# A change to a kernel

A Trainium2 kernel in raw Bass. Each change is traced through the code before it is run; then its result is given, and at the end why.

## The inputs

From the reference program:

~~~python
kernel_name = 'mk_decoder_preln_d1_seqx_r8_63ef2a'
~~~

The reference program's inputs, by name, type and shape:

~~~text
x: float32 [16, 256, 128]
ctx_1024: float32 [16, 64, 128]
mask_1x1xSxS2_ik0: int32 [1, 1, 256, 64]
L0_attn_ln_g: float32 [128]
L0_attn_ln_b: float32 [128]
L0_attn_W_in: float32 [512, 128]
L0_attn_W_x: float32 [96, 256]
L0_attn_W_dt: float32 [256, 64]
L0_attn_b_dt: float32 [256]
L0_attn_W_out: float32 [128, 256]
L0_attn_conv_w: float32 [256, 1, 4]
L0_attn_conv_b: float32 [256]
L0_attn_A_log: float32 [256, 16]
L0_attn_D_param: float32 [256]
L0_attn_alpha: float32 [1]
L0_xattn_w_q: float32 [128, 128]
L0_xattn_b_q: float32 [128]
L0_xattn_w_k: float32 [128, 128]
L0_xattn_b_k: float32 [128]
L0_xattn_w_v: float32 [128, 128]
L0_xattn_b_v: float32 [128]
L0_xattn_w_o: float32 [128, 128]
L0_xattn_b_o: float32 [128]
L0_ffn_W1: float32 [8, 128, 512]
L0_ffn_b1: float32 [8, 512]
L0_ffn_W2: float32 [8, 512, 128]
L0_ffn_b2: float32 [8, 128]
L0_ffn_Wg: float32 [128, 8]
L0_ffn_bg: float32 [8]
~~~

## The kernel

This version passes the check below. Parts that the changes do not touch are left out, as marked.

~~~python
import concourse.bass as bass
from concourse import mybir
from contextlib import ExitStack
ALU = mybir.AluOpType
ACT = mybir.ActivationFunctionType
BF16 = mybir.dt.bfloat16
F32 = mybir.dt.float32
I32 = mybir.dt.int32
U32 = mybir.dt.uint32
AX = mybir.AxisListType
P = 128
BATCH, SEQ, D = 16, 256, 128
DI, NST, DTR, TAPS = 256, 16, 64, 4
KEYS, HEADS, HD = 64, 16, 8
EXPERTS, HID = 8, 512
NB = 2
TOK = NB * SEQ
ROUNDS = BATCH // NB
DT = DI // P
NC = 4
CHUNKS = NB * NST // NC
STEPS = CHUNKS * DT
RING = 4
LAG = 2
# ... lines 25 to 29 left out
HC = HID // P
# ... lines 31 to 33 left out
class Marks:
    def __init__(self, sem, names):
        self.sem, self.names = sem, names.split()
    def at(self, name, r):
        return r * len(self.names) + self.names.index(name) + 1
    def all(self, r):
        return (r + 1) * len(self.names)
def decoder(nc, x, ctx_in, mask, ln_g, ln_b, W_in, W_x, W_dt, b_dt, W_out, conv_w, conv_b, A_log, D_param,
            alpha, w_q, b_q, w_k, b_k, w_v, b_v, w_o, b_o, W1, b1, W2, b2, Wg, bg,
            c_ident, c_center, c_mean, c_pick, c_pickmax, c_blk, c_iota, out):
    with ExitStack() as es:
        def sb(name, shape, dt=F32):
# ... lines 46 to 50 left out
        ident = sb("ident", [P, P])
        identb = sb("identb", [P, P], BF16)
        center = sb("center", [P, P])
        mean = sb("mean", [P, P])
# ... lines 55 to 60 left out
        E = sb("E", [P, NB, HP, SEQ])
        spare = E[:, :, :, :].rearrange("p b g s -> p (b g s)")
# ... lines 63 to 78 left out
        b1T = sb("b1T", [P, EXPERTS * HC])
# ... lines 80 to 93 left out
        onerow = sb("onerow", [1, P])
# ... lines 95 to 97 left out
        mask_i = sb("mask_i", [P, QT, KEYS], I32)
        keep = sb("keep", [P, QT, KEYS])
        kany = sb("kany", [P, QT])
        kanyb = borrow(P, QT * P).rearrange("p (t m) -> p t m", t=QT)
# ... lines 102 to 108 stand in the diff
        xin = sb("xin", [P, TOK // P, D])
        xT = sb("xT", [P, TOK])
        sq = sb("sq", [P, TOK])
        rstd = sb("rstd", [P, TOK])
        xn = sb("xn", [P, TOK])
# ... lines 114 to 117 left out
        dtr = sb("dtr", [DTR, TOK])
        S = sb("S", [96, 2, TOK], BF16)
# ... lines 120 to 130 left out
        yd = sb("yd", [P, DT, SEQ])
# ... lines 132 to 141 left out
        sqt = sb("sqt", [P, TOK])
        xq = sqt
        rstdt = sb("rstdt", [P, TOK])
# ... lines 145 to 148 left out
        rden = rstdt
        oT = sb("oT", [P, TOK])
        x2o = sb("x2o", [P, TOK])
# ... lines 152 to 157 stand in the diff
        lmax = sb("lmax", [P, TOK // P])
        lsum = sb("lsum", [P, TOK // P])
        top = sb("top", [P, TOK // P, 8])
        topi = sb("topi", [P, TOK // P, 8], U32)
        topf = sb("topf", [P, TOK // P, 2])
        gap = sb("gap", [P, TOK // P])
# ... lines 164 to 170 stand in the diff
        Y = ps("Y", [P, DT, SEQ])
        M = [ps("M0", [P, 512]), ps("M1", [P, 512])]
# ... lines 173 to 178 stand in the diff
        s_tc = sem("s_tc")
        s_pre = sem("s_pre")
        s_prea = sem("s_prea")
        s_pres = sem("s_pres")
        s_w1 = sem("s_w1")
        s_w2 = sem("s_w2")
        s_x = sem("s_x")
        s_c = sem("s_c")
        Ap = Marks(sem("Ap"), "tr cen1 var1 cen2 var2 cv0 cv1 rs0 rs1 wx wbc dt0 dt1")
        Aa = Marks(sem("Aa"), "xT sq1 ln1 rs1 sq2 ln2 rs2 h0 xh0 xh1 sr0 sr1 dtr S1 S2 az0 ea0 L0 S3 az1 ea1 L1")
        Av = Marks(sem("Av"), "xn h0a r1 zp0 r2 zp1")
        Ag = Marks(sem("Ag"), "xr dt0 dx0 dt1 dx1")
# ... lines 191 to 197 left out
        s_yd = sem("s_yd")
# ... lines 199 to 201 left out
        Tp = Marks(sem("Tp"), "ctr cen kv var q s0 s1 s2 s3 m st00 st01 st10 st11 o wo")
        Ta = Marks(sem("Ta"), "cT cT2 sq KT v ln rs m e00 e01 e10 e11 ld rd")
        Tv = Marks(sem("Tv"), "xq q mx0 mx1 mx2 mx3 ma mb mc md me n x2")
        Tg = Marks(sem("Tg"), "kb0 kb1")
        Fp = Marks(sem("Fp"), "cen var g x2 wT b2")
        Fa = Marks(sem("Fa"), "sq ln rs e ge wT")
        s_h = sem("s_h")
        s_hr = sem("s_hr")
        s_o = sem("s_o")
        s_ac = sem("s_ac")
        Fv = Marks(sem("Fv"), "xf mx sb x2 pe0 rs pr " + " ".join(f"{w}{t}" for w in "ti" for t in range(TOK // P))
                   + " tf gap gs w0 w1 h0 h1 g0 g1 wsel b2")
        s_x2 = sem("s_x2")
        s_x2in = [sem(f"s_x2in{q}") for q in range(2)]
        s_out = [sem(f"s_out{q}") for q in range(2)]
        xd = x.rearrange("b s d -> (b s) d")
        od = out.rearrange("b s d -> (b s) d")
# ... lines 219 to 249 left out
        def rounds(eng, body, drain):
            body(0, 0, ln=True, nxt=True, prev=False, tail=False)
            body(1, 1, ln=True, nxt=True, prev=True, tail=False)
            with eng.Fori(2, ROUNDS - 2, 2) as r:
                body(r, 0, ln=True, nxt=True, prev=True, tail=True)
# ... lines 255 to 266 stand in the diff
            body(ROUNDS - 1, 1, nxt=False)
        NTT = TOK // P
        TRIO = ((0, 1), (4, 5)), ((2, 3), (6, 7))
        def later(r, i=0, first=1):
            return not isinstance(r, int) or r > 0 or i >= first
# ... lines 272 to 274 left out
        def _(sp):
            for dst, src in loads:
                sp.dma_start(dst, src, allow_slow_non_contiguous=True).then_inc(s_w, 16)
            def load_x(r):
                if not isinstance(r, int) or r:
                    sp.wait_ge(Ap.sem, Ap.at("tr", r - 1))
                sp.dma_start(xin[:, :, :], xd[bass.ds(r * TOK, TOK), :].rearrange("(n p) d -> p n d", p=P)).then_inc(s_x, 16)
            def load_c(r):
                if not isinstance(r, int) or r:
                    sp.wait_ge(Tp.sem, Tp.at("ctr", r - 1))
                sp.dma_start(cin[:, :], cd[bass.ds(r * NB * KEYS, NB * KEYS), :]).then_inc(s_c, 16)
# ... lines 286 to 291 stand in the diff
            load_x(1)
            load_x(2)
            load_x(3)
            load_c(1)
            with sp.Fori(4, ROUNDS) as r:
                load_c(r - 2)
                store_x2(r - 4)
# ... lines 299 to 327 stand in the diff
                sp.wait_ge(s_out[q], 8 * ROUNDS)
        @block.tensor
        def _(pe):
            def mm(o, l, r_, start=True, stop=True, **kw):
                return pe.matmul(o, l, r_, start=start, stop=stop, **kw)
            pe.wait_ge(s_w, WALL)
            pe.wait_ge(s_pre, 1 + DT * TAPS)
            for i, (src, _, rows, cols) in enumerate(turns):
                if i >= 2:
                    pe.wait_ge(s_tc, i - 1)
                pe.transpose(T[i % 2][0:cols, 0:rows], src, ident[0:rows, 0:rows]).then_inc(s_tr, 1)
# ... lines 339 to 344 left out
            def turn_x(r):
                pe.wait_ge(s_x, 16 * (r + 1))
                if later(r):
                    pe.wait_ge(Av.sem, Av.all(r - 1))
                for t in range(NTT):
                    m = pe.transpose(M[1][:, t * P:(t + 1) * P], xin[:, t, :], ident[:, :])
                m.then_inc(Ap.sem, 1)
            def center_x(r, n):
                if n == 1:
                    pe.wait_ge(Aa.sem, Aa.at("xT", r))
                    mm(M[0][:, :], center[:, :], xT[:, :]).then_inc(Ap.sem, 1)
                else:
                    pe.wait_ge(Av.sem, Av.at("xn", r))
                    mm(M[0][:, :], center[:, :], xn[:, :]).then_inc(Ap.sem, 1)
# ... lines 359 to 382 left out
                    pe.wait_ge(Aa.sem, Aa.at("dtr", r))
# ... lines 384 to 406 left out
            def mixer_out(r):
                pe.wait_ge(s_gy, 4 * (r + 1))
                for d in range(DT):
                    m = mm(T[0][:, :], woutT[:, d, :], gy[:, d, :], start=d == 0, stop=d == DT - 1)
                m.then_inc(s_wo, 1)
# ... lines 412 to 414 left out
                    pe.wait_ge(Tv.sem, Tv.at("x2", r - 1))
# ... lines 416 to 430 left out
            def queries(r):
                pe.wait_ge(Tv.sem, Tv.at("xq", r))
                mm(T[1][:, :], attT[:, 0, :], xq[:, :]).then_inc(Tp.sem, 1)
# ... lines 434 to 444 left out
            def turn_max(r):
                pe.wait_ge(Tv.sem, Tv.at("me", r))
                for i in range(NB * QT):
                    m = pe.transpose(Tb[0:96, i * P:(i + 1) * P], nm[:, i, :, :], identb[:, :])
                m.then_inc(Tp.sem, 1)
            def scores_t(r, b, g):
# ... lines 451 to 463 left out
                m.then_inc(Tp.sem, 1)
            def values(r):
                pe.wait_ge(Ta.sem, Ta.at("e11", r))
                for b in range(NB):
                    for p in range(2):
                        for to, w in ((T[0], Vg[:, b, :, :]), (T[1], None)):
                            for j in range(P // GW):
                                hp = 2 * j + p
                                m = mm(to[j * GW:(j + 1) * GW, b * SEQ:(b + 1) * SEQ], ones[:, p, :] if w is None else w[:, hp, :],
                                       E[:, b, hp, :], start=p == 0, stop=p == 1, skip_group_check=True)
                m.then_inc(Tp.sem, 1)
# ... lines 475 to 480 stand in the diff
                        scores_t(r - 2, 1, k)
                    if k == 2:
                        values(r - 2)
                    if k == 4:
                        att_out(r - 2)
# ... lines 486 to 519 left out
                if ln:
                    if k == 12:
                        turn_x(r + 2)
                    if k == 13:
                        center_x(r + 2, 1)
                    if k == 14:
# ... lines 526 to 531 stand in the diff
                variance_x(0, n)
            conv(0, 0)
            conv(0, 1)
# ... lines 535 to 546 left out
            def sums(r, q, k, prev):
                if k >= LAG and (not isinstance(r, int) or r < ROUNDS):
                    sum_states(r, q, k - LAG)
                elif k < LAG and prev:
                    sum_states(r - 1, 1 - q, k - LAG + STEPS)
            def body(r, q, ln, nxt, prev, tail):
                for k in range(STEPS):
                    if k < LAG or k % (STEPS // NB) != LAG:
                        sums(r, q, k, prev)
                        slot(r, q, k, ln, nxt, prev, tail)
                    else:
                        slot(r, q, k, ln, nxt, prev, tail)
                        sums(r, q, k, prev)
                    if k + 4 < STEPS:
# ... lines 561 to 620 stand in the diff
                        up(r, q, e + 1)
                    if nxt:
                        route_pe(r + 1, 1 - q, e)
# ... lines 624 to 628 left out
        def _(act):
            A = act.activation
            act.preload_act_table_set(EXP_LN)
            act.wait_ge(s_w, WALL)
            A(Aneg[:, :, :], alog[:, :, :], ACT.Exp).then_inc(s_prea, 1)
            for i, (src, dst, rows, cols) in enumerate(turns):
                act.wait_ge(s_tr, i + 1)
                v = T[i % 2][0:cols, 0:rows]
                if isinstance(dst, int):
                    A(wdtrT[:, dst, :], v[:, 0:DTR], ACT.Copy)
                    A(wbcT[:, dst, :, :], v[:, DTR:96].unsqueeze(1).to_broadcast([P, 3, 2 * NST]), ACT.Copy).then_inc(s_tc, 1)
                else:
                    A(dst, v, ACT.Copy).then_inc(s_tc, 1)
            def square(producer, name, r, mk, bank, to):
                act.wait_ge(producer.sem, producer.at(name, r))
                A(to[:, :], bank, ACT.Square).then_inc(mk.sem, 1)
            def inverse_root(producer, name, r, mk, ln, bank, to):
                act.wait_ge(producer.sem, producer.at(name, r))
                A(to[:, :], bank, ACT.Ln, bias=epsc[:, 0:1]).then_inc(mk.sem, 1)
                act.wait_ge(mk.sem, mk.at(ln, r))
                A(to[:, :], to[:, :], ACT.Exp, scale=-0.5).then_inc(mk.sem, 1)
            def copy_x(r):
                act.wait_ge(Ap.sem, Ap.at("tr", r))
                if not isinstance(r, int) or r:
                    act.wait_ge(Ag.sem, Ag.at("xr", r - 1))
# ... lines 654 to 706 left out
            def copy_c(r):
                act.wait_ge(Tp.sem, Tp.at("ctr", r))
                src = T[1][:, 0:P].rearrange("p (b k) -> p b k", b=NB)
                A(cT[:, :, :], src, ACT.Copy).then_inc(Ta.sem, 1)
# ... lines 711 to 713 left out
            def copy_kv(r):
                act.wait_ge(Tp.sem, Tp.at("kv", r))
                if not isinstance(r, int) or r:
                    act.wait_ge(Tg.sem, Tg.at("kb1", r - 1))
                A(KT[:, :, :], T[1][:, 0:P].rearrange("p (b k) -> p b k", b=NB), ACT.Identity, bias=bk[:, 0:1]).then_inc(Ta.sem, 1)
                if not isinstance(r, int) or r:
                    act.wait_ge(Tp.sem, Tp.at("o", r - 1))
# ... lines 721 to 727 left out
            def copy_max(r):
                act.wait_ge(Tp.sem, Tp.at("m", r))
                A(nmT[:, :], Tb[0:96, 0:NB * SEQ], ACT.Copy).then_inc(Ta.sem, 1)
            def exps(r, b, g):
                act.wait_ge(Tp.sem, Tp.at(f"st{b}{g}", r))
                for h in range(2):
                    hp = TRIO[g][h][0]
                    m = A(E[:, b, hp:hp + 2, :], T[h][:, :].rearrange("p (i s) -> p i s", i=2), ACT.Exp)
                m.then_inc(Ta.sem, 1)
            def weight_sums(r):
                act.wait_ge(Tp.sem, Tp.at("o", r))
# ... lines 739 to 744 stand in the diff
                        exps(r - 2, 1, k)
                    if k == 2:
                        weight_sums(r - 2)
                if prev:
# ... lines 749 to 772 left out
                if ln:
                    if k == 12:
                        copy_x(r + 2)
                    if k == 13:
                        square(Ap, "cen1", r + 2, Aa, M[0][:, :], sq)
                    if k == 14:
# ... lines 779 to 784 stand in the diff
                square(Ap, f"cen{n}", 0, Aa, M[0][:, :], sq)
                inverse_root(Ap, f"var{n}", 0, Aa, f"ln{n}", M[1][:, :], rstd)
            scan_input(0)
# ... lines 788 to 804 left out
            def body(r, q, ln, nxt, prev, tail):
                for k in range(STEPS):
                    more = k + 3 < STEPS
                    if more or nxt:
                        rr, qq, kk = (r, q, k + 3) if more else (r + 1, 1 - q, k + 3 - STEPS)
# ... lines 810 to 840 stand in the diff
                        relus(r, e + 1)
                    if nxt:
                        route_act(r + 1, 1 - q, e)
# ... lines 844 to 847 left out
        def _(pool):
            TT = pool.tensor_tensor
            def residual(r, q):
                pool.wait_ge(Av.sem, Av.at("xn", r))
                if not isinstance(r, int) or r >= 2:
                    pool.wait_ge(s_x1, r - 1)
                TT(xres[:, q, :], xT[:, :], xn[:, :], ALU.add).then_inc(Ag.sem, 1)
            def steps_x(r, q, d):
                pool.wait_ge(Aa.sem, Aa.at(f"L{d}", r))
                pool.wait_ge(Av.sem, Av.at(f"zp{d}", r))
                TT(dtm[:, q, d, :], dtm[:, q, d, :], soft[:, d, :], ALU.add).then_inc(Ag.sem, 1)
                pool.wait_ge(Ag.sem, Ag.at(f"dt{d}", r))
                TT(dtx[:, q, d, :], dtm[:, q, d, :], xh[:, q, d, :], ALU.mult).then_inc(Ag.sem, 1)
            def inputs(r, q, k):
# ... lines 862 to 864 left out
                if k < DT:
                    pool.wait_ge(Ag.sem, Ag.at(f"dx{d}", r))
                if later(r, k, RING):
                    pool.wait_ge(s_sc, r * STEPS + k - RING + 1)
                TT(u[:, k % RING, :, :], Bs[:, (k // 2) % 2, :, :],
                   dtx[:, q, d, b * SEQ:(b + 1) * SEQ].unsqueeze(1).to_broadcast([P, NC, SEQ]), ALU.mult).then_inc(s_u, 1)
            def gate(r, q, b):
                for d in range(DT):
# ... lines 873 to 875 left out
                    TT(gy[:, d, b * SEQ:(b + 1) * SEQ], yd[:, d, :], sres[:, q, d, b * SEQ:(b + 1) * SEQ], ALU.mult).then_inc(s_gy, 1)
            def key_blocks(r, b):
                pool.wait_ge(Ta.sem, Ta.at("KT", r))
                TT(Kbd[:, b, :, :], KT[:, b, :].unsqueeze(1).to_broadcast([P, HEADS, KEYS]),
                   blk[:, :].unsqueeze(2).to_broadcast([P, HEADS, KEYS]), ALU.mult).then_inc(Tg.sem, 1)
            def slot(r, q, k, ln, nxt, prev, tail):
                if k == 11 and (not isinstance(r, int) or r < ROUNDS):
                    gate(r, q, 0)
                if prev:
                    if k == 3:
                        gate(r - 1, 1 - q, 1)
                    if 7 <= k < 9:
                        key_blocks(r - 1, k - 7)
                if nxt:
                    if k == 5:
                        residual(r + 1, 1 - q)
                    if 10 <= k < 12:
                        steps_x(r + 1, 1 - q, k - 10)
# ... lines 894 to 899 left out
            def body(r, q, ln, nxt, prev, tail):
                for k in range(STEPS):
                    if k + 2 < STEPS:
                        inputs(r, q, k + 2)
# ... lines 904 to 910 stand in the diff
            v.memset(ones[:, :, :], 0.0).then_inc(s_pres, 1)
            v.wait_ge(s_pres, 1)
            for i in range(2):
# ... lines 914 to 920 left out
            v.memset(onerow[:, :], 1.0).then_inc(s_pre, 1)
            v.wait_ge(s_w, WALL)
            for d in range(DT):
                for k in range(TAPS):
                    v.tensor_scalar(win_tap[:, d * TAPS + k, :], win_nat[:, d, :], convw[:, d, k:k + 1], None, ALU.mult).then_inc(s_pre, 1)
# ... lines 926 to 948 left out
            def normed(r, n):
                v.wait_ge(Aa.sem, Aa.at(f"rs{n}", r))
                if n == 1:
                    v.tensor_tensor(xn[:, :], M[0][:, :], rstd[:, :], ALU.mult).then_inc(Av.sem, 1)
                else:
                    v.scalar_tensor_tensor(xn2[:, :], M[0][:, :], gv[:, 0:1], rstd[:, :], ALU.mult, ALU.mult).then_inc(Av.sem, 1)
            def rest(r, q, n):
                if n == 1:
                    v.wait_ge(Aa.sem, Aa.at("S1", r))
                    v.tensor_tensor(left[:, :], M[1][0:96, :], S[:, q, :], ALU.subtract).then_inc(Av.sem, 1)
                else:
                    v.wait_ge(Aa.sem, Aa.at("S2", r))
                    v.tensor_tensor(left[64:96, :], left[64:96, :], S[64:96, q, :], ALU.subtract).then_inc(Av.sem, 1)
            def positive(r, q, d):
                v.wait_ge(Aa.sem, Aa.at(f"az{d}", r))
                v.tensor_scalar(dtm[:, q, d, :], M[d][:, :], bdt[:, d:d + 1], 0.0, ALU.add, ALU.max).then_inc(Av.sem, 1)
            def scan(r, k):
                g = r * STEPS + k
                v.wait_ge(s_ex, g + 1)
                v.wait_ge(s_u, g + 1)
                if later(r, k, 2):
                    v.wait_ge(s_pd, g - 1)
                v.tensor_tensor_scan(hst[:, k % 2].rearrange("p n s -> p (n s)"), dA[:, k % RING].rearrange("p n s -> p (n s)"),
                                     u[:, k % RING].rearrange("p n s -> p (n s)"), 0.0, ALU.mult, ALU.add).then_inc(s_sc, 1)
            def times_c(r, k):
                g = r * STEPS + k
                v.wait_ge(s_sc, g + 1)
                v.wait_ge(s_cp, (r * CHUNKS + k // 2 + 1) * PIECES)
                if later(r, k, RING):
                    v.wait_ge(s_ns, g - RING + 1)
                v.tensor_tensor(prod[:, k % RING, :, :], hst[:, k % 2, :, :], Cs[:, (k // 2) % 2, :, :], ALU.mult).then_inc(s_pd, 1)
            def skip(r, q, b):
                v.wait_ge(s_ns, r * STEPS + 8 * (b + 1))
                if b or not isinstance(r, int) or r:
                    v.wait_ge(s_gy, r * 4 + 2 * b)
                for d in range(DT):
                    v.scalar_tensor_tensor(yd[:, d, :], xh[:, q, d, b * SEQ:(b + 1) * SEQ], dpar[:, d:d + 1], Y[:, d, :],
                                           ALU.mult, ALU.add).then_inc(s_yd, 1)
            def mixer_out(r, q):
                v.wait_ge(s_wo, r + 1)
                if later(r):
                    v.wait_ge(Tv.sem, Tv.at("x2", r - 1))
                v.scalar_tensor_tensor(x1T[:, :], T[0][:, :], alph[:, 0:1], xres[:, q, :], ALU.mult, ALU.add).then_inc(s_x1, 1)
            def att_normed(r):
                v.wait_ge(Ta.sem, Ta.at("rs", r))
                v.tensor_tensor(xq[:, :], T[0][:, :], rstdt[:, :], ALU.mult).then_inc(Tv.sem, 1)
            def queries(r):
                v.wait_ge(Tp.sem, Tp.at("q", r))
                v.scalar_tensor_tensor(qT[:, :, :], T[1][:, :].rearrange("p (b s) -> p b s", b=NB), bq[:, 0:1],
                                       KA[:, :].unsqueeze(1).to_broadcast([P, NB, SEQ]), ALU.add, ALU.mult).then_inc(Tv.sem, 1)
            def maxima(r, i):
                v.wait_ge(Tp.sem, Tp.at(f"s{i}", r))
                for h in range(2):
                    m = v.tensor_reduce(mx[:, i, h * 8:h * 8 + 8], T[h][:, :].rearrange("p (h k) -> p h k", k=KEYS), AX.X, ALU.max)
                m.then_inc(Tv.sem, 1)
            def split_max(r):
                v.wait_ge(Tv.sem, Tv.at("mx3", r))
                v.tensor_scalar(nm[:, :, 0, 0:HEADS], mx[:, :, :], -1.0, None, ALU.mult).then_inc(Tv.sem, 1)
                v.wait_ge(Tv.sem, Tv.at("ma", r))
                v.scalar_tensor_tensor(mleft[:, :, :], mx[:, :, :], -1.0, nm[:, :, 0, 0:HEADS], ALU.mult, ALU.subtract).then_inc(Tv.sem, 1)
                v.wait_ge(Tv.sem, Tv.at("mb", r))
                v.tensor_copy(nm[:, :, 1, 0:HEADS], mleft[:, :, :]).then_inc(Tv.sem, 1)
                v.wait_ge(Tv.sem, Tv.at("mc", r))
                v.tensor_tensor(mleft[:, :, :], mleft[:, :, :], nm[:, :, 1, 0:HEADS], ALU.subtract).then_inc(Tv.sem, 1)
                v.wait_ge(Tv.sem, Tv.at("md", r))
                v.tensor_copy(nm[:, :, 2, 0:HEADS], mleft[:, :, :]).then_inc(Tv.sem, 1)
            def normalise(r):
                v.wait_ge(Ta.sem, Ta.at("rd", r))
                v.tensor_tensor(oT[:, :], T[0][:, :], rden[:, :], ALU.mult).then_inc(Tv.sem, 1)
            def att_out(r):
# ... lines 1019 to 1079 stand in the diff
                    go(v.tensor_reduce(lmax[:, :], lp, AX.X, ALU.max), "mx")
                    go(v.tensor_tensor(lg[:, :, :], lp, lmax[:, :].unsqueeze(2).to_broadcast([P, NTT, EXPERTS]), ALU.subtract), "sb")
                    v.wait_ge(Fp.sem, Fp.at("x2", r))
                    if not isinstance(r, int) or r >= 2:
                        v.wait_ge(s_out[q], 8 * (r - q))
                    go(v.tensor_copy(acc[q], G[1].rearrange("p (t d) -> p t d", t=NTT)), "x2")
                if e == 3:
                    v.wait_ge(Fa.sem, Fa.at("e", r))
                    go(v.tensor_reduce(lsum[:, :], pr[:, :, :], AX.X, ALU.add), "pe0")
                    go(v.reciprocal(lsum[:, :], lsum[:, :]), "rs")
                    go(v.tensor_tensor(pr[:, :, :], pr[:, :, :], lsum[:, :].unsqueeze(2).to_broadcast([P, NTT, EXPERTS]), ALU.mult), "pr")
                    v.memset(idle[:, 0:1], 0.0)
                    for t in range(NTT):
                        v.max(top[:, t, :], pr[:, t, :]).then_inc(Fv.sem, 1)
                    v.wait_ge(Fv.sem, Fv.at(f"t{NTT - 1}", r))
                    v.memset(idle[:, 1:2], 0.0)
                    for t in range(NTT):
                        v.max_index(topi[:, t, :], top[:, t, :], pr[:, t, :]).then_inc(Fv.sem, 1)
                    v.wait_ge(Fv.sem, Fv.at(f"i{NTT - 1}", r))
                    go(v.tensor_copy(topf[:, :, :], topi[:, :, 0:2]), "tf")
                    go(v.tensor_tensor(gap[:, :], top[:, :, 1], top[:, :, 0], ALU.subtract), "gap")
                if e == 5:
                    v.wait_ge(Fa.sem, Fa.at("ge", r))
# ... lines 1103 to 1106 left out
                    for i in range(2):
                        go(v.tensor_tensor(hot[:, i, :, :], topf[:, :, i:i + 1].to_broadcast([P, NTT, EXPERTS]), ib, ALU.is_equal), f"h{i}")
                    for i in range(2):
                        go(v.tensor_tensor(hot[:, i, :, :], hot[:, i, :, :], wt[:, i, :].unsqueeze(2).to_broadcast([P, NTT, EXPERTS]), ALU.mult), f"g{i}")
                    go(v.tensor_tensor(wsel[:, q, :, :], hot[:, 0, :, :], hot[:, 1, :, :], ALU.add), "wsel")
# ... lines 1112 to 1127 stand in the diff
_INS = ['x', 'ctx_1024', 'mask_1x1xSxS2_ik0', 'L0_attn_ln_g', 'L0_attn_ln_b', 'L0_attn_W_in', 'L0_attn_W_x',
        'L0_attn_W_dt', 'L0_attn_b_dt', 'L0_attn_W_out', 'L0_attn_conv_w', 'L0_attn_conv_b', 'L0_attn_A_log',
        'L0_attn_D_param', 'L0_attn_alpha', 'L0_xattn_w_q', 'L0_xattn_b_q', 'L0_xattn_w_k', 'L0_xattn_b_k',
# ... lines 1131 to 1156 left out
~~~

## The check

Each version is built for the chip and then run in the instruction-level simulator with its race detector on. The run must end, and the outputs must be finite and agree with the reference within bounds. A version can fail by a data race, a semaphore race, a deadlock, NaN or inf, wrong values, a read of memory that it has not written, or a refusal by the build. The simulator fills memory that was never written with NaN and refuses most reads of bytes that still belong to an earlier tile. The race detector takes semaphore waits and drains, with what follows from them, as order. Queue order serves between TensorE's matmuls and transposes, except in the row-tile case below; on another engine it does not order a compute instruction's write after an earlier compute instruction's read, whatever the distance. It also counts as data races, when nothing orders them, two engines on one PSUM bank and 32-partition quadrant, reads included; two matmuls from different row tiles of one tiling mode into one bank and quadrant; and two Pool instructions in which different Q7 cores both read or both write the same 16 partitions, the cores being counted from each operand's start partition. A wait on an engine's compute instruction covers its earlier compute instructions. Most reads of SBUF or PSUM bytes last written under another tensor's name are refused, padding included.

## Change 1, to the kernel above

~~~diff
--- before.py
+++ after.py
@@ -102,7 +102,6 @@
         KA = sb("KA", [P, SEQ])
         mbias = sb("mbias", [P, QT, KEYS], BF16)
         mbias2 = sb("mbias2", [P, QT, 2, KEYS], BF16)
-        w2s = spare.rearrange("p (e j c) -> p e j c", e=EXPERTS, j=HC)
         b2s = sb("b2s", [EXPERTS, D])
         wgs = sb("wgs", [P, EXPERTS])
         bgrow = sb("bgrow", [1, EXPERTS])
@@ -152,6 +151,7 @@
         x2d = nc.dram_tensor("x2d", (ROUNDS, P, TOK), F32).ap()
         x2c = [xin[:, :, :].rearrange("p t d -> p (t d)"), xT[:, :]]
         xf = [xn2, xn]
+        w2s = u[:, :, :, :].rearrange("p a n s -> p (a n s)").rearrange("p (e j c) -> p e j c", e=EXPERTS, j=HC)
         w1s = dA[:, :, :, :].rearrange("p a n s -> p (a n s)").rearrange("p (e h) -> p e h", e=EXPERTS)
         lg = sb("lg", [P, TOK // P, EXPERTS])
         pr = sb("pr", [P, TOK // P, EXPERTS])
@@ -164,7 +164,7 @@
         wt = sb("wt", [P, 2, TOK // P])
         hot = sb("hot", [P, 2, TOK // P, EXPERTS])
         wsel = sb("wsel", [P, 2, TOK // P, EXPERTS])
-        wselT = yd[0:EXPERTS, :, :].rearrange("p d s -> p (d s)")
+        wselT = dtr[0:EXPERTS, :]
         hid = [t[:, 0:2, :, :].rearrange("p a n s -> p (a n s)").rearrange("p (j t) -> p j t", j=HC) for t in (hst, prod)]
         acc = [xres[:, i, :].rearrange("p (t d) -> p t d", d=D) for i in range(2)]
         Rp = ps("Rp", [P, SPREADS, 2, SEQ])
@@ -173,6 +173,9 @@
         T = [ps("T0", [P, 512]), ps("T1", [P, 512])]
         Hid = [M[0][:, :], M[1][:, :]] + [Rp[:, i, :, :].rearrange("p n s -> p (n s)") for i in range(2)]
         G = [t.rearrange("p n s -> p (n s)") for t in (Rp[:, 2, :, :], Y[:, :, :])]
+        Ts = [T[0][:, :], T[1][:, :]]
+        G_first = Hid_first = Hid[0:2]
+        Ts_first = Hid[2:4]
         Tb = T[0][:, :].bitcast(BF16)
         s_w = sem("s_w")
         s_tr = sem("s_tr")
@@ -255,12 +258,15 @@
                 body(r + 1, 1, ln=True, nxt=True, prev=True, tail=True)
             body(ROUNDS - 2, 0, ln=False, nxt=True, prev=True, tail=True)
             body(ROUNDS - 1, 1, ln=False, nxt=False, prev=True, tail=True)
-            for k in range(STEPS):
-                drain(ROUNDS, 0, k, ln=False, nxt=False, prev=True, tail=True)
-            for k in range(5):
-                drain(ROUNDS + 1, 1, k, ln=False, nxt=False, prev=False, tail=True)
+            for n in range(DRAIN):
+                drain(n)
+        DRAIN = STEPS + 5
+        FIRST_UNIT = DRAIN - 2 * EXPERTS - 1
+        def drain_slot(n):
+            return dict(r=ROUNDS + n // STEPS, q=n // STEPS, k=n % STEPS, ln=False, nxt=False, prev=n < STEPS, tail=True)
+        def is_last(r):
+            return isinstance(r, int) and r == ROUNDS - 1
         def expert_rounds(eng, body):
-            body(0, 0, nxt=True)
             with eng.Fori(1, ROUNDS - 1, 2) as r:
                 body(r, 1, nxt=True)
                 body(r + 1, 0, nxt=True)
@@ -286,6 +292,14 @@
             def store_x2(r):
                 sp.wait_ge(Tv.sem, Tv.all(r))
                 sp.dma_start(x2d[r, :, :] if isinstance(r, int) else x2d[bass.ds(r, 1), :, :].rearrange("o p t -> p (o t)"), x2o[:, :]).then_inc(s_x2, 16)
+            def load_x2(r, q):
+                if not isinstance(r, int) or r >= 2:
+                    sp.wait_ge(Fp.sem, Fp.at("x2", r - 2))
+                src = x2d[r, :, :] if isinstance(r, int) else x2d[bass.ds(r, 1), :, :].rearrange("o p t -> p (o t)")
+                sp.dma_start(x2c[q], src).then_inc(s_x2in[q], 16)
+            def store(r, q):
+                sp.wait_ge(s_ac, (r + 1) * EXPERTS * NTT)
+                sp.dma_start(od[bass.ds(r * TOK, TOK), :].rearrange("(n p) d -> p n d", p=P), acc[q]).then_inc(s_out[q], 16)
             sp.sem_inc(s_x2, 16)
             load_x(0)
             load_c(0)
@@ -299,29 +313,27 @@
                 load_x(r)
             load_c(ROUNDS - 2)
             store_x2(ROUNDS - 4)
+            sp.wait_ge(Ag.sem, Ag.at("xr", ROUNDS - 1))
+            sp.wait_ge(Ap.sem, Ap.at("tr", ROUNDS - 1))
+            sp.wait_ge(s_x2, 16 * 3)
+            load_x2(0, 0)
+            load_x2(1, 1)
             load_c(ROUNDS - 1)
             store_x2(ROUNDS - 3)
             sp.wait_ge(s_sc, ROUNDS * STEPS)
             sp.dma_start(w1s, W1.rearrange("e c h -> c e h")).then_inc(s_w1, 16)
+            sp.dma_start(w2s, W2.rearrange("e (j p) c -> p e j c", p=P)).then_inc(s_w2, 16)
             store_x2(ROUNDS - 2)
-            sp.wait_ge(Tp.sem, Tp.at("o", ROUNDS - 1))
-            sp.dma_start(w2s[:, :, :, :], W2.rearrange("e (j p) c -> p e j c", p=P)).then_inc(s_w2, 16)
+            load_x2(2, 0)
             store_x2(ROUNDS - 1)
             sp.wait_ge(s_x2, 16 * (ROUNDS + 1))
-            def load_x2(r, q):
-                if not isinstance(r, int) or r >= 2:
-                    sp.wait_ge(Fp.sem, Fp.at("x2", r - 2))
-                src = x2d[r, :, :] if isinstance(r, int) else x2d[bass.ds(r, 1), :, :].rearrange("o p t -> p (o t)")
-                sp.dma_start(x2c[q], src).then_inc(s_x2in[q], 16)
-            def store(r, q):
-                sp.wait_ge(s_ac, (r + 1) * EXPERTS * NTT)
-                sp.dma_start(od[bass.ds(r * TOK, TOK), :].rearrange("(n p) d -> p n d", p=P), acc[q]).then_inc(s_out[q], 16)
-            load_x2(0, 0)
-            load_x2(1, 1)
-            with sp.Fori(0, ROUNDS // 2 - 1) as h:
-                for q in range(2):
-                    load_x2(2 * h + 2 + q, q)
-                    store(2 * h + q, q)
+            store(0, 0)
+            with sp.Fori(1, ROUNDS - 3, 2) as r:
+                for i in range(2):
+                    load_x2(r + 2 + i, (1, 0)[i])
+                    store(r + i, (1, 0)[i])
+            load_x2(ROUNDS - 1, 1)
+            store(ROUNDS - 3, 1)
             store(ROUNDS - 2, 0)
             store(ROUNDS - 1, 1)
             for q in range(2):
@@ -475,6 +487,51 @@
             def att_out(r):
                 pe.wait_ge(Tv.sem, Tv.at("n", r))
                 mm(T[1][:, :], attT[:, 3, :], oT[:, :]).then_inc(Tp.sem, 1)
+            def route_pe(r, q, e, G=G):
+                if e == 0:
+                    if later(r):
+                        pe.wait_ge(Fv.sem, Fv.at("b2", r - 1))
+                    pe.wait_ge(s_x2in[q], 8 * (r - q) + 16)
+                    mm(G[1], center[:, :], x2c[q]).then_inc(Fp.sem, 1)
+                if e == 1:
+                    pe.wait_ge(Fa.sem, Fa.at("sq", r))
+                    mm(G[0], mean[:, :], sq[:, :]).then_inc(Fp.sem, 1)
+                if e == 2:
+                    pe.wait_ge(Fv.sem, Fv.at("xf", r))
+                    for t in range(NTT):
+                        o = G[0][:, t * EXPERTS:(t + 1) * EXPERTS]
+                        mm(o, xf[q][:, t * P:(t + 1) * P], wgs[:, :], stop=False)
+                        m = mm(o, onerow[:, :], bgrow[:, :], start=False)
+                    m.then_inc(Fp.sem, 1)
+                    for t in range(NTT):
+                        m = pe.transpose(G[1][:, t * P:(t + 1) * P], x2c[q][:, t * P:(t + 1) * P], ident[:, :])
+                    m.then_inc(Fp.sem, 1)
+                if e == 6:
+                    pe.wait_ge(Fv.sem, Fv.at("wsel", r))
+                    for t in range(NTT):
+                        m = pe.transpose(G[0][0:EXPERTS, t * P:(t + 1) * P], wsel[:, q, t, :], ident[:, :])
+                    m.then_inc(Fp.sem, 1)
+                if e == 7:
+                    pe.wait_ge(Fa.sem, Fa.at("wT", r))
+                    pe.wait_ge(Fv.sem, Fv.at("x2", r))
+                    for t in range(NTT):
+                        m = mm(G[1][:, t * P:(t + 1) * P], wselT[:, t * P:(t + 1) * P], b2s[:, :])
+                    m.then_inc(Fp.sem, 1)
+            def up(r, q, e, Hid=Hid):
+                for j in range(HC):
+                    i = e * HC + j
+                    if later(r, i, len(Hid)):
+                        pe.wait_ge(s_hr, r * EXPERTS * HC + i - len(Hid) + 1)
+                    mm(Hid[i % len(Hid)], w1s[:, e, j * P:(j + 1) * P], xf[q][:, :]).then_inc(s_h, 1)
+            def down(r, q, e, Ts=Ts):
+                pe.wait_ge(s_hr, r * EXPERTS * HC + (e + 1) * HC)
+                if e >= 2 or not isinstance(r, int) or r:
+                    pe.wait_ge(s_ac, (r * EXPERTS + e - 1) * NTT)
+                for t in range(NTT):
+                    for j in range(HC):
+                        m = mm(Ts[e % 2][:, t * P:(t + 1) * P], hid[e % 2][:, j, t * P:(t + 1) * P], w2s[:, e, j, :],
+                               start=j == 0, stop=j == HC - 1)
+                m.then_inc(s_o, 1)
             def slot(r, q, k, ln, nxt, prev, tail):
                 if tail:
                     if k < 2:
@@ -526,6 +583,12 @@
                         variance_x(r + 2, 1)
                     if k == 15:
                         center_x(r + 2, 2)
+                if is_last(r):
+                    if k == 0:
+                        pe.wait_ge(Aa.sem, Aa.all(r))
+                        pe.wait_ge(Av.sem, Av.all(r))
+                    if k % 2:
+                        route_pe(0, 0, k // 2, G_first)
             turn_x(0)
             for n in (1, 2):
                 center_x(0, n)
@@ -561,60 +624,32 @@
                         spread(r, q, k // 2 + 2, k % 2)
                     elif nxt:
                         spread(r + 1, 1 - q, k // 2 + 2 - CHUNKS, k % 2)
-            def drain(r, q, k, ln, nxt, prev, tail):
-                sums(r, q, k, prev)
-                slot(r, q, k, ln, nxt, prev, tail)
+            def unit(m):
+                if m == 0:
+                    pe.wait_ge(Fv.sem, Fv.at("b2", 0))
+                    pe.wait_ge(s_w1, 16)
+                    up(0, 0, 0, Hid_first)
+                elif m % 2:
+                    if m == 1:
+                        pe.wait_ge(s_yd, ROUNDS * 4)
+                    if m // 2 + 1 < EXPERTS:
+                        up(0, 0, m // 2 + 1, Hid_first)
+                    route_pe(1, 1, m // 2)
+                else:
+                    if m == 2:
+                        pe.wait_ge(s_w2, 16)
+                    down(0, 0, m // 2 - 1, Ts_first)
+            def drain(n):
+                if n < LAG:
+                    sums(ROUNDS, 0, n, True)
+                slot(**drain_slot(n))
+                if n >= FIRST_UNIT:
+                    unit(n - FIRST_UNIT)
             rounds(pe, body, drain)
-            def route_pe(r, q, e):
-                if e == 0:
-                    if not isinstance(r, int) or r:
-                        pe.wait_ge(Fv.sem, Fv.at("b2", r - 1))
-                    pe.wait_ge(s_x2in[q], 8 * (r - q) + 16)
-                    mm(G[1], center[:, :], x2c[q]).then_inc(Fp.sem, 1)
-                if e == 1:
-                    pe.wait_ge(Fa.sem, Fa.at("sq", r))
-                    mm(G[0], mean[:, :], sqt[:, :]).then_inc(Fp.sem, 1)
-                if e == 2:
-                    pe.wait_ge(Fv.sem, Fv.at("xf", r))
-                    for t in range(NTT):
-                        o = G[0][:, t * EXPERTS:(t + 1) * EXPERTS]
-                        mm(o, xf[q][:, t * P:(t + 1) * P], wgs[:, :], stop=False)
-                        m = mm(o, onerow[:, :], bgrow[:, :], start=False)
-                    m.then_inc(Fp.sem, 1)
-                    for t in range(NTT):
-                        m = pe.transpose(G[1][:, t * P:(t + 1) * P], x2c[q][:, t * P:(t + 1) * P], ident[:, :])
-                    m.then_inc(Fp.sem, 1)
-                if e == 6:
-                    pe.wait_ge(Fv.sem, Fv.at("wsel", r))
-                    for t in range(NTT):
-                        m = pe.transpose(G[0][0:EXPERTS, t * P:(t + 1) * P], wsel[:, q, t, :], ident[:, :])
-                    m.then_inc(Fp.sem, 1)
-                if e == 7:
-                    pe.wait_ge(Fa.sem, Fa.at("wT", r))
-                    pe.wait_ge(Fv.sem, Fv.at("x2", r))
-                    for t in range(NTT):
-                        m = mm(G[1][:, t * P:(t + 1) * P], wselT[:, t * P:(t + 1) * P], b2s[:, :])
-                    m.then_inc(Fp.sem, 1)
-            for e in range(EXPERTS):
-                route_pe(0, 0, e)
-            def up(r, q, e):
-                for j in range(HC):
-                    i = e * HC + j
-                    if i >= 4 or not isinstance(r, int) or r:
-                        pe.wait_ge(s_hr, r * EXPERTS * HC + i - 3)
-                    mm(Hid[i % 4], w1s[:, e, j * P:(j + 1) * P], xf[q][:, :]).then_inc(s_h, 1)
-            def down(r, q, e):
-                pe.wait_ge(s_hr, r * EXPERTS * HC + (e + 1) * HC)
-                if e >= 2 or not isinstance(r, int) or r:
-                    pe.wait_ge(s_ac, (r * EXPERTS + e - 1) * NTT)
-                for t in range(NTT):
-                    for j in range(HC):
-                        m = mm(T[e % 2][:, t * P:(t + 1) * P], hid[e % 2][:, j, t * P:(t + 1) * P], w2s[:, e, j, :],
-                               start=j == 0, stop=j == HC - 1)
-                m.then_inc(s_o, 1)
-            pe.wait_ge(s_w1, 16)
-            up(0, 0, 0)
-            pe.wait_ge(s_w2, 16)
+            pe.wait_ge(s_hr, EXPERTS * HC)
+            pe.wait_ge(s_ac, EXPERTS * NTT)
+            pe.wait_ge(Tv.sem, Tv.all(ROUNDS - 1))
+            up(1, 1, 0)
             def expert_body(r, q, nxt):
                 for e in range(EXPERTS):
                     if e + 1 < EXPERTS:
@@ -739,6 +774,27 @@
                 A(rden[:, :], T[1][:, :], ACT.Ln).then_inc(Ta.sem, 1)
                 act.wait_ge(Ta.sem, Ta.at("ld", r))
                 A(rden[:, :], rden[:, :], ACT.Exp, scale=-1.0).then_inc(Ta.sem, 1)
+            def route_act(r, q, e, G=G):
+                if e == 0:
+                    square(Fp, "cen", r, Fa, G[1], sq)
+                if e == 1:
+                    inverse_root(Fp, "var", r, Fa, "ln", G[0], rstd)
+                if e == 3:
+                    act.wait_ge(Fv.sem, Fv.at("sb", r))
+                    A(pr[:, :, :], lg[:, :, :], ACT.Exp).then_inc(Fa.sem, 1)
+                if e == 4:
+                    act.wait_ge(Fv.sem, Fv.at("gap", r))
+                    A(wt[:, 1, :], gap[:, :], ACT.Exp).then_inc(Fa.sem, 1)
+                if e == 6:
+                    act.wait_ge(Fp.sem, Fp.at("wT", r))
+                    A(wselT[:, :], G[0][0:EXPERTS, :], ACT.Copy).then_inc(Fa.sem, 1)
+            def relus(r, e, Hid=Hid):
+                for j in range(HC):
+                    i = e * HC + j
+                    act.wait_ge(s_h, r * EXPERTS * HC + i + 1)
+                    if j == 0 and (e >= 2 or not isinstance(r, int) or r):
+                        act.wait_ge(s_o, r * EXPERTS + e - 1)
+                    A(hid[e % 2][:, j, :], Hid[i % len(Hid)], ACT.Relu, bias=b1T[:, i:i + 1]).then_inc(s_hr, 1)
             def slot(r, q, k, ln, nxt, prev, tail):
                 if tail:
                     if k < 2:
@@ -779,6 +835,8 @@
                         inverse_root(Ap, "var1", r + 2, Aa, "ln1", M[1][:, :], rstd)
                     if k == 15:
                         square(Ap, "cen2", r + 2, Aa, M[0][:, :], sq)
+                if is_last(r) and k % 2:
+                    route_act(0, 0, k // 2, G_first)
             act.wait_ge(s_pre, NPRE + 1)
             copy_x(0)
             for n in (1, 2):
@@ -810,31 +868,17 @@
                         copy_spread(rr, kk // 2, kk % 2)
                         decays(rr, qq, kk)
                     slot(r, q, k, ln, nxt, prev, tail)
-            rounds(act, body, slot)
-            def route_act(r, q, e):
-                if e == 0:
-                    square(Fp, "cen", r, Fa, G[1], sqt)
-                if e == 1:
-                    inverse_root(Fp, "var", r, Fa, "ln", G[0], rstdt)
-                if e == 3:
-                    act.wait_ge(Fv.sem, Fv.at("sb", r))
-                    A(pr[:, :, :], lg[:, :, :], ACT.Exp).then_inc(Fa.sem, 1)
-                if e == 4:
-                    act.wait_ge(Fv.sem, Fv.at("gap", r))
-                    A(wt[:, 1, :], gap[:, :], ACT.Exp).then_inc(Fa.sem, 1)
-                if e == 6:
-                    act.wait_ge(Fp.sem, Fp.at("wT", r))
-                    A(wselT[:, :], G[0][0:EXPERTS, :], ACT.Copy).then_inc(Fa.sem, 1)
-            for e in range(EXPERTS):
-                route_act(0, 0, e)
-            def relus(r, e):
-                for j in range(HC):
-                    i = e * HC + j
-                    act.wait_ge(s_h, r * EXPERTS * HC + i + 1)
-                    if j == 0 and (e >= 2 or not isinstance(r, int) or r):
-                        act.wait_ge(s_o, r * EXPERTS + e - 1)
-                    A(hid[e % 2][:, j, :], Hid[i % 4], ACT.Relu, bias=b1T[:, i:i + 1]).then_inc(s_hr, 1)
-            relus(0, 0)
+            def drain(n):
+                slot(**drain_slot(n))
+                m = n - FIRST_UNIT
+                if m == 0:
+                    relus(0, 0, Hid_first)
+                elif m > 0 and m % 2:
+                    if m // 2 + 1 < EXPERTS:
+                        relus(0, m // 2 + 1, Hid_first)
+                    route_act(1, 1, m // 2)
+            rounds(act, body, drain)
+            relus(1, 0)
             def expert_body(r, q, nxt):
                 for e in range(EXPERTS):
                     if e + 1 < EXPERTS:
@@ -904,7 +948,7 @@
                     elif nxt:
                         inputs(r + 1, 1 - q, k + 2 - STEPS)
                     slot(r, q, k, ln, nxt, prev, tail)
-            rounds(pool, body, slot)
+            rounds(pool, body, lambda n: slot(**drain_slot(n)))
         @block.vector
         def _(v):
             v.memset(Vg[:, :, :, :], 0.0)
@@ -1019,61 +1063,13 @@
                 v.wait_ge(Tp.sem, Tp.at("wo", r))
                 v.wait_ge(s_x2, 16 * (r + 1))
                 v.scalar_tensor_tensor(x2o[:, :], T[1][:, :], bo[:, 0:1], x1T[:, :], ALU.add, ALU.add).then_inc(Tv.sem, 1)
-            def slot(r, q, k, ln, nxt, prev, tail):
-                if k == 10 and (not isinstance(r, int) or r < ROUNDS):
-                    skip(r, q, 0)
-                if tail:
-                    if k == 3:
-                        normalise(r - 2)
-                    if k == 4:
-                        att_out(r - 2)
-                if prev:
-                    if k == 2:
-                        skip(r - 1, 1 - q, 1)
-                    if k == 4:
-                        mixer_out(r - 1, 1 - q)
-                    if k == 8:
-                        att_normed(r - 1)
-                        queries(r - 1)
-                    if 9 <= k < 13:
-                        maxima(r - 1, k - 9)
-                    if k == 12:
-                        split_max(r - 1)
-                if nxt:
-                    if k == 1:
-                        normed(r + 1, 2)
-                    if k == 9:
-                        rest(r + 1, 1 - q, 1)
-                        positive(r + 1, 1 - q, 0)
-                    if k == 10:
-                        rest(r + 1, 1 - q, 2)
-                        positive(r + 1, 1 - q, 1)
-                if ln and k == 15:
-                    normed(r + 2, 1)
-            normed(0, 1)
-            normed(0, 2)
-            rest(0, 0, 1)
-            positive(0, 0, 0)
-            rest(0, 0, 2)
-            positive(0, 0, 1)
-            scan(0, 0)
-            normed(1, 1)
-            def body(r, q, ln, nxt, prev, tail):
-                for k in range(STEPS):
-                    if k + 1 < STEPS:
-                        scan(r, k + 1)
-                    elif nxt:
-                        scan(r + 1, 0)
-                    times_c(r, k)
-                    slot(r, q, k, ln, nxt, prev, tail)
-            rounds(v, body, slot)
-            def route(r, q, e):
+            def route(r, q, e, G=G):
                 def go(ins, name):
                     ins.then_inc(Fv.sem, 1)
                     v.wait_ge(Fv.sem, Fv.at(name, r))
                 if e == 1:
                     v.wait_ge(Fa.sem, Fa.at("rs", r))
-                    v.tensor_tensor(xf[q][:, :], G[1], rstdt[:, :], ALU.mult).then_inc(Fv.sem, 1)
+                    v.tensor_tensor(xf[q][:, :], G[1], rstd[:, :], ALU.mult).then_inc(Fv.sem, 1)
                 if e == 2:
                     v.wait_ge(Fp.sem, Fp.at("g", r))
                     lp = G[0][:, 0:NTT * EXPERTS].rearrange("p (t e) -> p t e", t=NTT)
@@ -1112,16 +1108,72 @@
                 if e == 7:
                     v.wait_ge(Fp.sem, Fp.at("b2", r))
                     go(v.tensor_tensor(acc[q], acc[q], G[1].rearrange("p (t d) -> p t d", t=NTT), ALU.add), "b2")
-            for e in range(EXPERTS):
-                route(0, 0, e)
+            def add(r, q, e, Ts=Ts):
+                v.wait_ge(s_o, r * EXPERTS + e + 1)
+                if e:
+                    v.wait_ge(s_ac, (r * EXPERTS + e) * NTT)
+                for t in range(NTT):
+                    v.scalar_tensor_tensor(acc[q][:, t, :], Ts[e % 2][:, t * P:(t + 1) * P], wsel[:, q, t, e:e + 1], acc[q][:, t, :],
+                                           ALU.mult, ALU.add).then_inc(s_ac, 1)
+            def slot(r, q, k, ln, nxt, prev, tail):
+                if k == 10 and (not isinstance(r, int) or r < ROUNDS):
+                    skip(r, q, 0)
+                if tail:
+                    if k == 3:
+                        normalise(r - 2)
+                    if k == 4:
+                        att_out(r - 2)
+                if prev:
+                    if k == 2:
+                        skip(r - 1, 1 - q, 1)
+                    if k == 4:
+                        mixer_out(r - 1, 1 - q)
+                    if k == 8:
+                        att_normed(r - 1)
+                        queries(r - 1)
+                    if 9 <= k < 13:
+                        maxima(r - 1, k - 9)
+                    if k == 12:
+                        split_max(r - 1)
+                if nxt:
+                    if k == 1:
+                        normed(r + 1, 2)
+                    if k == 9:
+                        rest(r + 1, 1 - q, 1)
+                        positive(r + 1, 1 - q, 0)
+                    if k == 10:
+                        rest(r + 1, 1 - q, 2)
+                        positive(r + 1, 1 - q, 1)
+                if ln and k == 15:
+                    normed(r + 2, 1)
+                if is_last(r) and k % 2:
+                    route(0, 0, k // 2, G_first)
+            normed(0, 1)
+            normed(0, 2)
+            rest(0, 0, 1)
+            positive(0, 0, 0)
+            rest(0, 0, 2)
+            positive(0, 0, 1)
+            scan(0, 0)
+            normed(1, 1)
+            def body(r, q, ln, nxt, prev, tail):
+                for k in range(STEPS):
+                    if k + 1 < STEPS:
+                        scan(r, k + 1)
+                    elif nxt:
+                        scan(r + 1, 0)
+                    times_c(r, k)
+                    slot(r, q, k, ln, nxt, prev, tail)
+            def drain(n):
+                slot(**drain_slot(n))
+                m = n - FIRST_UNIT
+                if m > 0 and m % 2 == 0:
+                    add(0, 0, m // 2 - 1, Ts_first)
+                    route(1, 1, m // 2 - 1)
+            rounds(v, body, drain)
             def expert_body(r, q, nxt):
                 for e in range(EXPERTS):
-                    v.wait_ge(s_o, r * EXPERTS + e + 1)
-                    if e:
-                        v.wait_ge(s_ac, (r * EXPERTS + e) * NTT)
-                    for t in range(NTT):
-                        v.scalar_tensor_tensor(acc[q][:, t, :], T[e % 2][:, t * P:(t + 1) * P], wsel[:, q, t, e:e + 1], acc[q][:, t, :],
-                                               ALU.mult, ALU.add).then_inc(s_ac, 1)
+                    add(r, q, e)
                     if nxt:
                         route(r + 1, 1 - q, e)
             expert_rounds(v, expert_body)
~~~

### Trace

1. Diff hunks, in order.
- `w2s` leaves `spare` (in E) and becomes a view of `u`.
- `wselT` moves from `yd` to `dtr[0:8]`.
- `Ts`, `G_first`, `Hid_first` (M0, M1) and `Ts_first` (Rp banks 0 and 1) are new.
- `rounds` calls `drain(n)` for `DRAIN` trips; `expert_rounds` loses `body(0, 0)`.
- SP loads x2 rounds 0 and 1 early, both weights after `s_sc`, then runs a new store loop.
- PE, ACT and Vector: routing of round 0 goes into mixer round 7, and experts of round 0 plus routing of round 1 go into the drain. Route scratch is now `sq`/`rstd`, not `sqt`/`rstdt`.

2. Constants. ROUNDS=8, STEPS=8*2=16, NTT=4, HC=4. DRAIN=21, FIRST_UNIT=21-16-1=4, so n=4..20 gives m=0..16. `drain_slot(15)` is r=8, k=15, prev true; `drain_slot(16)` is r=9, q=1, k=0, prev false; the last is k=4. These are the old two loops. PE keeps `sums` for n=0,1 only, and the old call did nothing for k>=LAG at r=8. The trips agree.

3. Can SP's `wait_ge(s_x2, 16 * 3)` be met by mixed DMA increments? The Trainium skill (DMA page) warns that two DMAs in flight on one semaphore can fill each other's count. Here `store_x2(r+1)` waits `Tv.all(r+1)`, and Vector's `att_out(r+1)` first waits `s_x2 >= 16*(r+2)`, so store r has landed before store r+1 is issued. SP has already passed store 4's issue, so s_x2 is at least 80; x2d[0] and x2d[1] are settled. Before `load_x2(2, 0)` comes store 6's issue, so store 5 and all before it have landed.

4. Do the early loads overwrite live xin or xT? `load_x2(0, 0)` writes xin after `Ap.at("tr", 7)`, PE's last reading transpose. `load_x2(1, 1)` writes xT after `Ag.at("xr", 7)`: Pool's residual reads xT and waits `Av.at("xn", 7)`, which follows PE's cen1 through ACT. xn's Pool read is covered too: `xf[1]` is written only after a chain from s_x2in[1]. That question ends there.

5. Weights. dA and u are both read by scans; SP waits `s_sc >= 128`, the count after scan(7,15), and each scan waited s_ex and s_u. w2s needs 8*4*128=4096 elements; u viewed as RING*NC*SEQ is 4*4*256=4096. u's declaration is left out, so its dtype is not seen. The removed `Tp.at("o", 7)` wait guarded E, no longer the destination.

6. M0/M1 as G during round 7. PE at k=0 waits `Aa.all(7)` and `Av.all(7)`, which cover every ACT and Vector read of the mixer's M banks. With nxt and ln false, the printed mixer calls make no new M use. Within routing: cen to M1, var to M0 after `Fa sq`, logits to M0 after `Fv xf` (which follows `Fa rs`, so the var read is over), transposes to M1 after the same wait. wT to M0 after `Fv wsel`; b2 to M1 after `Fv x2`. Each bank has one engine at a time.

7. Scratch. ACT writes sq after `Fp cen`, later in PE order than the mixer variance reading sq. rstd's last mixer reader is `normed(7, 2)`, inside Av.all(7). xn2 is written at k=3 after `Fa rs`, behind ACT's `scan_input` read. dtr is written after `Fp wT`, behind PE's dt reads. For round 1, `Fp cen`, `var` and `wT` again follow the round 0 reads in PE order.

8. acc[0] is xres[:,0], read by `mixer_out(6, 0)` on Vector at k=4 and overwritten by route e=2 at k=5. Queue order would not be enough. Between them `go(..., "mx")` waits on Vector's own later instruction, which covers mixer_out. For acc[1], mixer_out(7,1) at n=4 precedes route(1,1,2) at n=10, again behind `go` waits.

9. Round 7 progress. PE k=3 needs ACT's sq at k=1; Vector k=3 needs ACT rs at k=3; PE k=5 needs xf from k=3. ACT k=7 needs sb from Vector k=5; Vector k=7 needs that exp. ACT k=9 needs gap from k=7; Vector k=11 needs ge. PE k=13 needs wsel from k=11; ACT k=13 needs wT; PE k=15 needs wT's copy; Vector k=15 needs b2. Each cross wait points to the same or an earlier slot. SP issued the x2 load behind xr(7), a round 6 event. Some attention slot lines are left out; the printed calls add no backward wait.

10. Unit 0. PE waits `Fv b2` of round 0, issued by Vector at k=15 after times_c(7,15), so hst's last read is covered when ACT writes hid[0]. hid[1] is prod[0:2]; its PE reads are at n=0,1, before up's s_h. M0/M1: i=2 waits s_hr>=1, i=31 waits s_hr>=30, right for two banks. s_w1 arrives: SP before it needs store 5, from round 7 k=4.

11. Later units. m=1 waits `s_yd >= 32` (2*2*8), so Vector has finished Y before route_pe(1,1,0) writes it. m=2: down(0) waits s_hr>=4, an ACT relu behind all spread copies, then writes Rp0. Expert e goes up at m=2e-1 (e=0 at 0) and down at 2e+2; relus(0,e) waits s_o>=e-1, from down(e-2) at m=2e-2, earlier. Middle, m=8: down(3) needs s_ac>=8, adds 0 and 1, done by Vector m=4. Last, m=16: down(7) needs s_hr>=32 and s_ac>=24; relus(0,7) ran at m=13, add 5 at m=12. Routing of round 1 mirrors this: wsel at Vector m=12, PE m=13, ACT m=13, PE m=15, Vector m=16. No cycle appears.

12. Hand-over. PE waits `s_hr >= 32` (M free), `s_ac >= 32` (Rp0/Rp1 free of Vector) and `Tv.all(7)` (T free) before `up(1, 1, 0)`. relus(1,0) waits s_o>=7, the last reader of hid[0]. `expert_rounds` starts at r=1 with routing 1 done; the end of the PE expert body is left out.

13. SP tail. load(2,0) waits Fp x2(0), met in round 7 at k=5, so store 7 is not blocked. store 0 waits s_ac 32. Loop r=1: load 3, store 1, load 4, store 2; r=3: load 5, store 3, load 6, store 4. Then load 7 and stores 5, 6, 7. Parities match q. route(2) waits s_out[0]>=16, from store 0; PE's round 2 waits s_x2in[0]>=32, already issued.

14. Weighing. No fault was found. The riskiest access is ACT's relu into hst and prod while the attention drain runs; `pe.wait_ge(Fv.sem, Fv.at("b2", 0))` closes it for hst and the n=0,1 sums in PE order for prod. Remaining doubt lies in undisplayed aliases and dtypes. The forecast is a pass.

Verdict before the run: it passes the check (chance of passing: 85 in 100).

### Result

The version passed the check.

## Why change 1 passed

A near version failed with a data race:

~~~text
RaceCondition: Single-core race (core 0)
READ(sqt) without proper synchronization with prior op WRITE(sqt) which is DVE instruction #530, but this READ is only synchronized with DVE instructions through #525.
Prior Instruction I-8600 : DVE TensorTensor wait:S[Ta]>=105 out=[dt.float32@sqt_set:[[512, 128], [1, 512]]] in=[dt.float32@T0_set:[[512, 128], [1, 512]], dt.float32@rstdt_set:[[512, 128], [1, 512]]] op=AluOpType.mult  update:S[Tv]++1
[cut]
~~~

From that version to this one:

~~~diff
--- before.py
+++ after.py
@@ -496,5 +496,5 @@
                 if e == 1:
                     pe.wait_ge(Fa.sem, Fa.at("sq", r))
-                    mm(G[0], mean[:, :], sqt[:, :]).then_inc(Fp.sem, 1)
+                    mm(G[0], mean[:, :], sq[:, :]).then_inc(Fp.sem, 1)
                 if e == 2:
                     pe.wait_ge(Fv.sem, Fv.at("xf", r))
~~~

The easiest place to break is the routing scratch. Routing of rounds 0 and 1 now overlaps the attention tail, which still uses `sqt` (`xq = sqt`). This version squares into `sq` on ACT, and PE reads it: `mm(G[0], mean[:, :], sq[:, :])` after `Fa.at("sq", r)`.

The near version kept `sqt` in that matmul alone. The message names a Vector write of `sqt` from T0 and `rstdt`, waiting `Ta>=105`. Ta has 14 marks and `rs` is the seventh, so 7*14+7=105: `att_normed(7)`, at drain n=8. The reader is not named; likely it is `route_pe(1, 1, 1)` at n=7, whose waits do not cover that write. The operand would also be the wrong buffer, so wrong values would be expected (not run to that point).

In the passing kernel before the change, routing also used `sqt`, but `load_x2(0, 0)` came after `sp.wait_ge(s_x2, 16 * (ROUNDS + 1))`, behind all attention output.

With `sq`, the mixer's last read precedes `Fp cen` through PE's waits for `Aa.all(7)` and `Av.all(7)`, and round 1 follows `Fv b2` of round 0. The rule, from the task's check and the message: a cross-engine read needs semaphore order after the write.

On a chip. No chip run of this version is shown, and a pass in the simulator leaves that open.

The trace in hindsight. The forecast was right. Step 7 decided it, closing `sq` and `rstd`.

One clause of step 10 is false: for "hid[1] is prod[0:2]" it says "its PE reads are at n=0,1", and step 14 repeats this with "the n=0,1 sums in PE order for prod". The sums at n=0,1 are steps 14 and 15, slots 2 and 3 by `k % RING`; prod[0:2] last holds steps 12 and 13, summed in round 7. The order still holds.

Step 7 says the round 1 events "follow the round 0 reads in PE order"; for `rstd` the reader is Vector, and `Fv.at("b2", r - 1)` orders it.

Steps 5, 7 and 9 leaned on left-out lines (u's dtype, the xn2 and dt reads, slot lines); the pass settles these for the check.

To carry over. When a stage is moved to overlap another and its scratch is renamed, check that writer and reader on every engine use the new buffer.
